# A change to a kernel

A Trainium2 kernel in raw Bass. Each change is traced through the code before it is run; then its result is given, and at the end why.

## The inputs

From the reference program:

~~~python
kernel_name = 'mk_prb_d1_jaxref_r8_6170c3'
~~~

The reference program's inputs, by name, type and shape:

~~~text
L0_attn_x: float32 [4, 1024, 128]
L0_attn_w_attn: float32 [128, 2056]
L0_attn_w_proj: float32 [1024, 128]
L0_attn_ln_w: float32 [64]
L0_ffn_ln_g: float32 [128]
L0_ffn_ln_b: float32 [128]
L0_ffn_Wr: float32 [128, 7]
L0_ffn_W1: float32 [7, 128, 512]
L0_ffn_W3: float32 [7, 128, 512]
L0_ffn_W2: float32 [7, 512, 128]
L0_ffn_W1s: float32 [128, 512]
L0_ffn_W3s: float32 [128, 512]
L0_ffn_W2s: float32 [512, 128]
~~~

## The kernel

This version passes the check below. Parts that the changes do not touch are left out, as marked.

~~~python
import math
from contextlib import ExitStack
import numpy as np
import concourse.bass as bass
from concourse import mybir
from concourse.alu_op_type import AluOpType as ALU
B, T, C = 4, 1024, 128
NB = 8
NBLK = B * NB
KVH = 8
HD = 64
NE = 7
CAP = 366
SLOT = 384
FF = 512
LAG = 4
GUARD = 1e-15
# ... lines 18 to 24 stand in the diff
UNIT_END = (1, 5, 11, 19)
# ... lines 26 to 36 stand in the diff
        self.engine, self.at = engine, {}
    def wait_ge(self, sem, value):
        if self.at.get(sem.name, 0) < value:
            self.engine.wait_ge(sem, value)
            self.at[sem.name] = value
def step_of(n):
    p, r = divmod(n, 20)
    m = 0 if r < 2 else 1 if r < 6 else 2 if r < 12 else 3
    i = r - UNIT_START[m]
    return p, m, i, 2 * m + i if i < 2 else i - 2
def due(t, offset, first=0, last=31):
    p, r = divmod(t - T0 - offset, 20)
    return p if r == 0 and first <= p <= last else None
def side_jobs(t):
# ... lines 51 to 72 stand in the diff
        if (p := due(t, at, FIRST_EXPERT, FIRST_EXPERT + 2 * NE - 2)) is not None and (p - FIRST_EXPERT) % 2 == 0:
            jobs.extend((kind, (p - FIRST_EXPERT) // 2, *rest) for kind, *rest in job)
    return jobs
def ring_banks():
    bank, before, last, at = {}, {}, {}, 0
    for t in range(LASTT):
        ring = (6, 7) if t < T0 else (5, 6, 7)
        for job in side_jobs(t):
            if job[0] == "down" and job[2] > 0:
                bank[job] = bank["down", job[1], 0]
# ... lines 83 to 85 left out
            before[job] = last.get(bank[job])
            last[bank[job]] = job
    return bank, before
def block_program(nc, x, w_qkv, w_gate, wvT, w_proj, ln_w2, ln_g, ln_b, wr, w1, w3, w2, w1s, w3s, w2s, const,
# ... lines 90 to 93 left out
    v, s, te, g, sy = nc.vector, nc.scalar, nc.tensor, nc.gpsimd, nc.sync
# ... lines 95 to 99 left out
    with ctx:
        def sb(name, cols, dt=f32):
            return ctx.enter_context(nc.sbuf_tensor(name, [128, cols], dt))
# ... lines 103 to 110 left out
        K_ = sb("consts", NCONST)
        ident, utri, ustr, ones = (K_[:, o:o + 128] for o in (C_ID, C_UT, C_US, C_ONE))
        acc = sb("acc", NBLK * C)
        XTh, XTl = sb("XTh", NBLK * 128, f32r), sb("XTl", NBLK * 128, f32r)
        Wh, Wl = sb("Wh", 2048, f32r), sb("Wl", 2048, f32r)
        Wgh, Wgl = sb("Wgh", 8, f32r), sb("Wgl", 8, f32r)
        Wp = sb("Wp", 1024)
        GB = sb("GB", 2)
        WR = sb("WR", 16)
        negG = sb("negG", 256)
        ES, EB = sb("ES", 384), sb("EB", 384)
        gk = sb("gk", 64)
        idx_s, idx_g = sb("idx_s", 64, u32), sb("idx_g", 64, u32)
        SM = sb("SM", 1024)
# ... lines 125 to 132 stand in the diff
            def take(n):
                a = at[0]
                at[0] += n
                assert at[0] <= NU, at
                return U[:, a:a + n]
            return take
        take = carve(0)
        QK = [take(3072) for _ in range(2)]
# ... lines 141 to 153 stand in the diff
        GTe = take(1536)
        take = carve(0)
        W32 = take(2048)
        HL = take(64)
        take = carve(3072)
        RW_ = take(2048)
        wpr = take(1024)
        take = carve(6912)
        XC = [take(1024) for _ in range(2)]
        hT = take(4096)
        W1S, W3S, W2S = take(512), take(512), take(512)
        GT = [take(2048) for _ in range(2)]
        SIL = [take(512) for _ in range(2)]
        Z0 = GT[1][:, 0:896]
        take = carve(EXPERTS)
        hn = take(4096)
        wv_ = take(512)
        P = [ctx.enter_context(nc.psum_tensor(f"P{i}", [128, 512], f32)) for i in range(8)]
        s_c, s_w, s_hd, s_z, s_sc, s_ye, s_out, s_wp, s_ws, s_ew, s_xe, s_hr, s_k1 = sems(
            "s_c s_w s_hd s_z s_sc s_ye s_out s_wp s_ws s_ew s_xe s_hr s_k1")
# ... lines 174 to 176 left out
        s_yg = [sem(f"s_yg{i}") for i in range(NYG)]
        p_xt, p_gate, p_ht, p_rt, p_ca, p_cb, p_sd, p_wv, p_wpe, p_cs, p_hc, p_tt, p_cn = sems(
            "p_xt p_gate p_ht p_rt p_ca p_cb p_sd p_wv p_wpe p_cs p_hc p_tt p_cn")
        p_s, p_av, p_q, p_k, p_proj, p_max, p_fin, p_wp, p_xe, p_up, p_dn = sems(
            "p_s p_av p_q p_k p_proj p_max p_fin p_wp p_xe p_up p_dn")
        a_wg, a_xth, a_ht, a_silu, a_wv, a_wh, a_wp, a_ex, a_hs, a_es, a_e1 = sems(
            "a_wg a_xth a_ht a_silu a_wv a_wh a_wp a_ex a_hs a_es a_e1")
        a_sq, a_qh, a_kh, a_raw, a_v, a_d, a_y, a_ysq, a_yt, a_xet, a_esilu, a_ye = sems(
            "a_sq a_qh a_kh a_raw a_v a_d a_y a_ysq a_yt a_xet a_esilu a_ye")
        v_z, v_wgl, v_st, v_ag, v_rs, v_xc, v_hn, v_xtl, v_gt, v_add, v_wl, v_hl, v_one = sems(
            "v_z v_wgl v_st v_ag v_rs v_xc v_hn v_xtl v_gt v_add v_wl v_hl v_one")
        v_ch, v_lg, v_na, v_z1, v_pre, v_lG, v_hc, v_ng, v_esd, v_es = sems(
            "v_ch v_lg v_na v_z1 v_pre v_lG v_hc v_ng v_esd v_es")
        v_ro, v_oh, v_tot, v_cnt, v_is, v_ig, v_e1, v_gk = sems("v_ro v_oh v_tot v_cnt v_is v_ig v_e1 v_gk")
        v_t, v_mx, v_ql, v_kl, v_cos, v_mred, v_f, v_wp, v_cmb, v_eg = sems(
            "v_t v_mx v_ql v_kl v_cos v_mred v_f v_wp v_cmb v_eg")
        g_hn, g_sin, g_rot, g_sel, g_n1, g_n2 = sems("g_hn g_sin g_rot g_sel g_n1 g_n2")
        BANK, BEFORE = ring_banks()
        def read_out(job):
            kind, i = job[0], job[1]
# ... lines 197 to 203 stand in the diff
                return v_mred, 4 * i + job[2] + 1
            if kind == "fin":
                return a_yt, 2 * i + job[2] + 1
            if kind == "wp":
                return v_wp, 2 * i + job[2] + 1
            if kind == "xe":
                return a_xet, i + 1
            if kind == "up":
# ... lines 212 to 229 left out
        sdn, srr, svv, shf, stm, sgg = ([SM[:, 64 + 32 * n + 16 * i:80 + 32 * n + 16 * i] for i in range(2)]
# ... lines 231 to 236 left out
        def _(eng):
# ... lines 238 to 253 left out
            for i in range(2):
                half = slice(64 * i, 64 * i + 64)
# ... lines 256 to 271 left out
            def load_expert(e, up):
                if up:
# ... lines 274 to 287 left out
            for t in range(LASTT):
                for job in side_jobs(t - 3):
                    if job[0] == "k":
                        u, half = job[1:]
                        cols = slice(512 * half, 512 * half + 512)
                        sp.wait_ge(s_k1, 64 * u)
                        sp.wait_ge(a_kh, 2 * u + half + 1)
                        sy.dma_start(k_d[0, :, cols], Kh[0][64:128, cols].bitcast(f32)).then_inc(s_kd[half], 16)
                        sp.wait_ge(v_kl, 2 * u + half + 1)
                        sy.dma_start(k_d[1, :, cols], Kl[0][64:128, cols].bitcast(f32)).then_inc(s_kd[half], 16)
                        sp.wait_ge(s_kd[half], 32 * (u + 1))
                        for kt in (Kh[0], Kl[0]):
                            sy.dma_start(kt[64:128, cols].bitcast(f32), kt[0:64, cols].bitcast(f32)).then_inc(s_k0[half], 16)
                if (p := due(t, 0)) is not None and p % 2 == 0:
                    u = p // 2
                    sp.wait_ge(p_s, 40 * u)
                    for half in range(2):
                        sp.wait_ge(s_kd[half], 32 * (u + 1))
                    for n, kt in enumerate((Kh[1], Kl[1])):
                        for rows in (slice(0, 64), slice(64, 128)):
                            sy.dma_start(kt[rows, :].bitcast(f32), k_d[n]).then_inc(s_k1, 16)
                if (p := due(t, 5, 0, 30)) is not None:
# ... lines 310 to 320 stand in the diff
                    at = max(FIRST_COMBINE + 3 * (16 * b + 17), 20 * (8 * b + 7) + 54) + 1
                    if t == T0 + at:
                        sp.wait_ge(v_wp, 8 * b + 8)
# ... lines 324 to 333 left out
        def _(eng):
            pe = Passed(eng)
            def bank_of(job):
                last = BEFORE[job]
                if last is not None:
                    pe.wait_ge(*read_out(last))
                elif BANK[job] == 4:
                    pe.wait_ge(v_add, 8)
                elif BANK[job] == 5:
                    pe.wait_ge(v_cnt, 1)
                elif BANK[job] == 6:
# ... lines 345 to 347 left out
                return P[BANK[job]]
            def setup(t):
                for b in range(B):
                    for i in range(2):
                        if t == 24 + 28 * b + 4 * i:
# ... lines 353 to 355 left out
                            for q in range(4):
                                o = 512 * i + 128 * q
                                tr = te.transpose(P[6][:, 128 * q:128 * q + 128], XC[b % 2][:, o:o + 128], ident)
                            tr.then_inc(p_xt, 1)
                    for i in range(2):
                        if t == 32 + 28 * b + i:
                            pe.wait_ge(v_wgl, 1)
                            pe.wait_ge(v_xtl, 2 * b + i + 1)
                            for k in range(NB * b + 4 * i, NB * b + 4 * i + 4):
                                for n, (xt, wg) in enumerate(((XTh, Wgh), (XTh, Wgl), (XTl, Wgh))):
                                    mm = te.matmul(P[5][:, 8 * k:8 * k + 8], xt[:, 128 * k:128 * k + 128], wg[:, :],
# ... lines 367 to 369 left out
                    for i in range(2):
                        if t == 38 + 28 * b + 4 * i:
# ... lines 372 to 376 left out
                            for q in range(4):
                                o = 1024 * b + 512 * i + 128 * q
                                tr = te.transpose(P[7][:, 128 * q:128 * q + 128], hn[:, o:o + 128], ident)
                            tr.then_inc(p_ht, 1)
# ... lines 381 to 399 left out
                for gi in range(8):
                    for half in range(2):
                        if t == min(68 + 24 * gi + 6 * half, 231):
                            pe.wait_ge(v_add, gi)
                            for q in range(2 * half, 2 * half + 2):
                                for f in range(4):
                                    pe.wait_ge(v_gt, 4 * gi + f + 1)
                                    mm = te.matmul(P[4][:, 128 * q:128 * q + 128],
# ... lines 408 to 411 left out
                if t == 135:
                    pe.wait_ge(s_wp, 96)
                    for hh in range(2):
# ... lines 415 to 418 left out
                        half = slice(64 * hh, 64 * hh + 64)
                        for u in range(4):
                            mm = te.matmul(P[6 + hh][:, 64 * u:64 * u + 64], wv_[half, 128 * u:128 * u + 128],
                                           K_[half, C_H:C_H + 64], start=True, stop=True)
                        mm.then_inc(p_wv, 1)
                for i in range(2):
                    if t == 149 + i:
                        wp_v = wpr.rearrange("p (h a n) -> p a h n", a=2, n=128)
                        half = slice(64 * i, 64 * i + 64)
                        pe.wait_ge(v_hl, 1)
                        pe.wait_ge(a_wv, i + 1)
                        for hh in range(2):
                            mm = te.matmul(P[6 + i][64 * hh:64 * hh + 64, :], HLm[half, :], wp_v[half, hh],
                                           start=True, stop=True)
                        mm.then_inc(p_wpe, 1)
                if t == 151:
                    pe.wait_ge(v_z1, 1)
                    pe.wait_ge(v_lg, 1)
                    te.matmul(P[5][:, 0:256], utri, RW[:, 3, 0:256], start=True, stop=True)
                    te.matmul(P[5][:, 256:512], ones, RW[:, 3, 0:256], start=True, stop=True).then_inc(p_cs, 1)
                if t == 166:
                    pe.wait_ge(v_hc, 1)
                    for i in range(2):
                        tr = te.transpose(P[5][:, 128 * i:128 * i + 128], Hc[:, 128 * i:128 * i + 128], ident)
                    tr.then_inc(p_hc, 1)
                if t == 184:
                    pe.wait_ge(v_oh, 1)
                    pe.wait_ge(a_hs, 1)
                    te.matmul(P[5][:, :], ones, RW_[:, 1536:2048], start=True, stop=True).then_inc(p_tt, 1)
                if t == 186:
                    pe.wait_ge(v_tot, 1)
                    te.matmul(P[5][:, :], ustr, RW_[:, 1536:2048], start=True, stop=True).then_inc(p_cn, 1)
            def side(job):
                kind = job[0]
                if kind == "proj":
                    u, blk = job[1:]
                    o, hu = 1024 * (u // 4) + 128 * blk, u % 4
                    pb = bank_of(job)
                    pe.wait_ge(v_wl, 4)
                    for n, (xt, w) in enumerate(((XTh, Wh), (XTh, Wl), (XTl, Wh))):
# ... lines 459 to 471 stand in the diff
                    qk = QK[u % 2].rearrange("p (k n) -> p k n", k=NB)
                    pb = bank_of(job)
                    pe.wait_ge(g_rot, 8 * u + 4 * half + 4)
                    for q in range(4):
                        tr = te.transpose(pb[:, 128 * q:128 * q + 128], qk[:, 4 * half + q, 256:384], ident)
                    tr.then_inc(p_k, 1)
                elif kind == "max":
                    p, m = job[1:]
# ... lines 480 to 486 stand in the diff
                    p, half = job[1:]
                    pb = bank_of(job)
                    pe.wait_ge(g_n2, p + 1)
                    for q in range(4):
                        o = 512 * half + 128 * q
                        tr = te.transpose(pb[:, 128 * q:128 * q + 128], Y[p % 2][:, o:o + 128], ident)
                    tr.then_inc(p_fin, 1)
                elif kind == "wp":
                    u, half = job[1:]
                    h = 2 * u % 8
                    pb = bank_of(job)
                    pe.wait_ge(a_yt, 4 * u + 4)
                    for q in range(4):
                        o = 512 * half + 128 * q
                        for pp in range(2):
                            mm = te.matmul(pb[:, 128 * q:128 * q + 128], YT[pp][:, o:o + 128],
                                           Wp[:, 128 * (h + pp):128 * (h + pp) + 128], start=pp == 0, stop=pp == 1)
                    mm.then_inc(p_wp, 1)
                elif kind == "xe":
                    e = job[1]
                    pb = bank_of(job)
                    pe.wait_ge(s_xe, 16 * (e + 1))
                    for q in range(3):
                        tr = te.transpose(pb[:, 128 * q:128 * q + 128], XE[:, 128 * q:128 * q + 128], ident)
                    tr.then_inc(p_xe, 1)
                elif kind == "up":
                    e, n = job[1:]
                    w, f = n // 4, n % 4
                    pb = bank_of(job)
                    pe.wait_ge(a_xet, e + 1)
                    pe.wait_ge(s_ew, 48 * (e + 1))
                    te.matmul(pb[:, 0:384], EW[w][:, 128 * f:128 * f + 128], XET, start=True, stop=True).then_inc(p_up, 1)
                else:
                    e, q = job[1:]
                    pb = bank_of(job) if q == 0 else P[BANK[job]]
                    for f in range(4):
                        pe.wait_ge(v_eg, 4 * e + f + 1)
                        mm = te.matmul(pb[:, 128 * q:128 * q + 128], GTe[:, 384 * f + 128 * q:384 * f + 128 * q + 128],
                                       EW[2][:, 128 * f:128 * f + 128], start=f == 0, stop=f == 3)
                    if q == 2:
                        mm.then_inc(p_dn, 1)
            def scores(n):
# ... lines 529 to 538 stand in the diff
                else:
                    pe.wait_ge(s_k1, 64 * (p // 2 + 1))
                if n < NS:
                    pe.wait_ge(a_silu, 32)
                    pe.wait_ge(v_gt, 32)
                else:
                    q, m0, i0, _ = step_of(n - NS)
                    if i0 < 2:
                        pe.wait_ge(v_t, 8 * q + 2 * m0 + i0 + 1)
                    else:
                        pe.wait_ge(a_sq, n - NS + 1)
                te.matmul(P[si][:, 0:cols], Kh[ki][:, 128 * j:128 * j + 128], rq, start=True, stop=False)
                te.matmul(P[si][:, 0:cols], Kl[ki][:, 128 * j:128 * j + 128], rq, start=False, stop=True).then_inc(p_s, 1)
            def values(n):
                p, m, i, j = step_of(n)
# ... lines 554 to 566 stand in the diff
                    for hd in range(2):
                        at = 128 * hd if i == 1 else 256 * hd + 128 * kb
                        o = 256 * (m % 2) + 128 * kb + 64 * hd
                        mm = te.matmul(ob[:, o:o + 64], a_[:, at:at + 128], vt, start=i == kb == hd == 0,
                                       stop=i == 2 * m + 1 and kb == hd == 1)
                mm.then_inc(p_av, 1)
            for t in range(LASTT):
                n = t - T0
                if t < T0:
                    setup(t)
                if 0 <= n < NSTEP:
# ... lines 578 to 585 stand in the diff
            ac.wait_ge(s_w, 64)
            s.activation(Wgh[:, :], WR[:, 8:16], ACT.Copy).then_inc(a_wg, 1)
            def setup(t):
                for b in range(B):
                    for i in range(2):
                        o = 1024 * b + 512 * i
                        if t == 24 + 28 * b + 4 * i:
                            ac.wait_ge(p_xt, 2 * b + i + 1)
                            s.activation(XTh[:, o:o + 512], P[6][:, :], ACT.Copy).then_inc(a_xth, 1)
# ... lines 595 to 603 left out
                if t == 135:
                    for hh in range(2):
                        ac.wait_ge(p_wv, hh + 1)
                        s.activation(W4[:, :, 384 + 64 * hh:448 + 64 * hh],
                                     P[6 + hh][:, 0:256].rearrange("p (u n) -> p u n", u=4), ACT.Copy).then_inc(a_wv, 1)
# ... lines 609 to 611 left out
                if t in (137, 139, 141, 143):
                    o = 256 * (t - 137)
                    ac.wait_ge(a_wv, 2)
                    s.activation(Wh[:, o:o + 512], W32[:, o:o + 512], ACT.Copy).then_inc(a_wh, 1)
                if t in (149, 150):
                    i = t - 149
                    ac.wait_ge(p_wpe, i + 1)
                    s.activation(Wp[:, 512 * i:512 * i + 512], P[6 + i][:, :], ACT.Copy).then_inc(a_wp, 1)
                if t == 167:
                    ac.wait_ge(p_hc, 1)
                    s.activation(Hs, P[5][:, 0:256], ACT.Copy).then_inc(a_hs, 1)
# ... lines 623 to 628 left out
            def decays(p, m):
                un = 4 * p + m
# ... lines 631 to 633 left out
                if un < 3:
# ... lines 635 to 637 left out
                else:
                    ac.wait_ge(v_t, 2 * (un - 3) + 2)
                for k2 in range(2):
                    n = NB * KVH * b + KVH * (2 * m + k2) + h
                    lo, hi = (0, 256) if k2 == 0 else (256, 384)
                    ex = s.activation(D[un % 3][:, lo:hi], HR[:, 256 * m + 128 * k2:256 * m + 256], ACT.Exp,
                                      scale=0.5, bias=negG[:, n:n + 1])
                ex.then_inc(a_d, 1)
            def side(job):
                kind = job[0]
                if kind == "proj":
                    u, blk = job[1:]
                    idx, pb = 8 * u + blk, P[BANK[job]]
                    vt = Vt[u % 2].rearrange("p (k n d) -> p k n d", k=NB, d=64)[:, blk]
# ... lines 652 to 655 left out
                    s.activation(RAW[blk % 2 if u > 0 else 0], pb[:, 0:384], ACT.Copy).then_inc(a_raw, 1)
                    ac.wait_ge(v_one, 2)
                    if u > 1:
                        ac.wait_ge(p_av, 40 * (u - 1))
# ... lines 660 to 673 stand in the diff
                    ac.wait_ge(p_k, 2 * u + half + 1)
                    if u:
                        ac.wait_ge(p_s, 20 * (2 * u - 1))
                    s.activation(Kh[0][:, 512 * half:512 * half + 512], P[BANK[job]][:, :], ACT.Copy).then_inc(a_kh, 1)
                elif kind == "fin":
                    p, half = job[1:]
                    ac.wait_ge(p_fin, 2 * p + half + 1)
                    ac.wait_ge(v_f, 15 * p + 3)
                    s.activation(YT[p % 2][:, 512 * half:512 * half + 512], P[BANK[job]][:, :], ACT.Copy).then_inc(a_yt, 1)
                elif kind == "xe":
# ... lines 684 to 686 left out
                    s.activation(XET, P[BANK[job]][:, 0:384], ACT.Identity, scale=GB[:, 0:1],
                                 bias=GB[:, 1:2]).then_inc(a_xet, 1)
                elif kind == "up" and job[2] < 4:
# ... lines 690 to 692 left out
                    s.activation(GTe[:, 384 * f:384 * f + 384], P[BANK[job]][:, 0:384], ACT.Silu).then_inc(a_esilu, 1)
                elif kind == "down" and job[2] == 2:
# ... lines 695 to 697 left out
                    s.activation(YE, P[BANK[job]][:, 0:384], ACT.Copy).then_inc(a_ye, 1)
            def square(n):
                p, m, i, j = step_of(n)
                b, h, un = p // 8, p % 8, 4 * p + m
                a_, ps = A[n % NA], P[n % NS]
                if n >= NA:
                    q, m0, i0, _ = step_of(n - NA)
                    ac.wait_ge(v_mx, 16 * q + MAXOPS[m0] + max(i0, 1))
                    if m0 == i0 == 0:
                        ac.wait_ge(p_max, 4 * q + 1)
                if i < 2:
                    td = TD[:, 512 * i:512 + 256 * i]
                    ac.wait_ge(v_t, 8 * p + 2 * m + i + 1)
                    if n >= NA:
                        ac.wait_ge(p_av, n - NA + 1)
                    s.activation(a_[:, 0:512 - 256 * i], td, ACT.Square).then_inc(a_sq, 1)
                else:
                    c = ES_AT[m] + 16 * m * b + KVH * j + h
                    ac.wait_ge(v_es, 1)
                    ac.wait_ge(p_s, n + 1)
                    s.activation(a_, ps[:, :], ACT.Square, scale=ES[:, c:c + 1], bias=EB[:, c:c + 1]).then_inc(a_sq, 1)
            for t in range(LASTT):
                n = t - T0
                if t < T0:
                    setup(t)
# ... lines 723 to 737 stand in the diff
                    s.activation(YT[p % 2][:, 0:1008].rearrange("p (n d) -> p n d", d=63),
                                 Y[p % 2].rearrange("p (n d) -> p n d", d=64)[:, :, 0:63], ACT.Square).then_inc(a_ysq, 1)
# ... lines 740 to 761 stand in the diff
                    ve.wait_ge(done, at + 4 + 3 * n)
                    v.scalar_tensor_tensor(res, tmp, 1.5, res, ALU.add, ALU.mult).then_inc(done, 1)
                    yield
            def norms():
                for b in range(B):
                    mv, (var, half, tmp, rs) = norm_small(b)
                    st = SM[:, 256 + 48 * b:304 + 48 * b]
                    for layer in range(2):
# ... lines 770 to 789 left out
                        yield from rsqrt(var, half, tmp, rs, v_rs, 12 * lb + 1)
# ... lines 791 to 798 left out
                        for k in range(NB):
                            nm = v.tensor_scalar(xout[:, 128 * k:128 * k + 128], xin[:, 128 * k:128 * k + 128],
                                                 mv[:, k, 0:1], rs[:, k:k + 1], ALU.subtract, ALU.mult)
# ... lines 802 to 891 left out
            def route():
# ... lines 893 to 941 left out
                for sh in (2, 4, 8, 16, 32):
                    a_, b_ = pf[cur], pf[1 - cur]
# ... lines 944 to 955 left out
                v.tensor_tensor(cnt, cnt, P[5][:, :], ALU.add).then_inc(v_cnt, 1)
                yield
                ve.wait_ge(v_cnt, 1)
# ... lines 959 to 990 left out
                v.tensor_tensor(e1, M12[:, 1], M12[:, 0], ALU.subtract).then_inc(v_e1, 1)
# ... lines 992 to 1004 left out
            def setup(t):
                for b in range(B):
                    for i in range(2):
                        if t == 24 + 28 * b + 4 * i:
                            o = 1024 * b + 512 * i
                            ve.wait_ge(a_xth, 2 * b + i + 1)
                            v.tensor_tensor(XTl[:, o:o + 512], P[6][:, :], XTh[:, o:o + 512].bitcast(f32),
                                            ALU.subtract).then_inc(v_xtl, 1)
# ... lines 1013 to 1022 left out
                for gi in range(8):
                    if t == min(80 + 24 * gi, 231):
                        o = 512 * gi
                        ve.wait_ge(p_sd, gi + 1)
                        v.tensor_tensor(acc[:, o:o + 512], P[4][:, :], acc[:, o:o + 512], ALU.add).then_inc(v_add, 1)
                if t in (138, 140, 142, 144):
                    o = 256 * (t - 138)
                    ve.wait_ge(a_wh, (t - 138) // 2 + 1)
                    v.tensor_tensor(Wl[:, o:o + 512], W32[:, o:o + 512], Wh[:, o:o + 512].bitcast(f32),
                                    ALU.subtract).then_inc(v_wl, 1)
# ... lines 1033 to 1042 left out
            def side(job):
                kind = job[0]
                if kind == "max":
                    p, m = job[1:]
                    ve.wait_ge(p_max, 4 * p + m + 1)
                    v.tensor_reduce(M_[p % 2].rearrange("p (k a) -> p a k", a=2)[:, :, 2 * m:2 * m + 2],
                                    P[BANK[job]][:, :].rearrange("p (a k t) -> p a k t", a=2, k=2), AX,
                                    ALU.max).then_inc(v_mred, 1)
                elif kind == "wp":
# ... lines 1052 to 1054 left out
                    ve.wait_ge(v_add, 8)
                    ve.wait_ge(v_wp, 2 * u + half)
                    ve.wait_ge(v_cmb, added)
                    v.tensor_tensor(acc[:, o:o + 512], P[BANK[job]][:, :], acc[:, o:o + 512], ALU.add).then_inc(v_wp, 1)
                elif kind == "up" and job[2] >= 4:
# ... lines 1060 to 1063 left out
                    v.tensor_tensor(gt, gt, P[BANK[job]][:, 0:384], ALU.mult).then_inc(v_eg, 1)
            def side_after_act(job):
                kind = job[0]
                if kind == "proj":
                    u, blk = job[1:]
                    idx = 8 * u + blk
                    ve.wait_ge(a_v, idx + 1)
                    if u == 1:
# ... lines 1072 to 1090 stand in the diff
                    cols = slice(512 * half, 512 * half + 512)
                    ve.wait_ge(a_kh, 2 * u + half + 1)
                    v.tensor_tensor(Kl[0][:, cols], P[BANK[job]][:, :], Kh[0][:, cols].bitcast(f32),
                                    ALU.subtract).then_inc(v_kl, 1)
            def diagonal(n):
                p, m, i, j = step_of(n)
                if i > 1:
                    return
                un = 4 * p + m
                cols = 512 - 256 * i
                lo, hi = (256, 384) if i else (0, 256)
                td = TD[:, 512 * i:512 * i + cols].rearrange("p (a t) -> p a t", a=2)
                sc = P[n % NS][:, 0:cols].rearrange("p (a t) -> p a t", a=2)
                ve.wait_ge(g_sel, un + 1)
                ve.wait_ge(p_s, n + 1)
                if un > 0:
                    q, m0 = divmod(un - 1, 4)
                    ve.wait_ge(a_sq, 20 * q + UNIT_START[m0] + i + 1)
                v.scalar_tensor_tensor(td, sc, 8.0 * GUARD, bc(D[un % 3][:, lo:hi], 1, 2), ALU.add,
                                       ALU.mult).then_inc(v_t, 1)
            def maxima(n):
# ... lines 1112 to 1118 stand in the diff
                    ve.wait_ge(p_max, un - 2)
                    v.tensor_tensor(run.rearrange("p (a t) -> p a t", a=2)[:, :, 128:256], part,
# ... lines 1121 to 1127 stand in the diff
                    v.tensor_tensor(pr, pr, A[(n - 1) % NA][:, 0:256].rearrange("p (a t) -> p a t", a=2),
                                    ALU.max).then_inc(v_mx, 1)
                elif i > 2:
                    last = i == 2 * m + 1
                    ve.wait_ge(v_mx, at + i - 1)
                    if last:
                        ve.wait_ge(p_max, un - 2)
                    v.tensor_tensor(run if last else PRUN, PRUN, a_, ALU.max).then_inc(v_mx, 1)
            def finish(p):
                i = p % 2
                y3 = Y[i].rearrange("p (n d) -> p n d", d=64)
                ve.wait_ge(a_y, 2 * p + 2)
                ve.wait_ge(v_mred, 4 * p + 4)
                v.scalar_tensor_tensor(sdn[i], M_[i], 1e-6, y3[:, :, 63], ALU.mult, ALU.add).then_inc(v_f, 1)
# ... lines 1142 to 1148 stand in the diff
                yield
# ... lines 1150 to 1156 stand in the diff
            added = projected = 0
            for t in range(LASTT):
                n = t - T0
                if t < 135:
                    next(norming, None)
                if t < T0:
                    if 135 <= t < 173:
                        next(deciding[0], None)
# ... lines 1165 to 1178 stand in the diff
                    k, c = added // 2, added // 2 + 32 * (added % 2)
                    i = added % NYG
                    a_ = acc[:, 128 * k:128 * k + 128]
                    ve.wait_ge(s_yg[i], 16 * (added // NYG + 1))
                    ve.wait_ge(v_gk, 1)
                    ve.wait_ge(v_cmb, added)
                    ve.wait_ge(v_wp, projected)
# ... lines 1186 to 1193 stand in the diff
            def normalise(b):
                mv, (_, _, _, rs) = norm_small(b)
                po.wait_ge(v_xc, b + 1)
                po.wait_ge(v_rs, 12 * (2 * b + 2))
                for k in range(NB):
                    o = 1024 * b + 128 * k
                    nm = g.tensor_scalar(hn[:, o:o + 128], XC[b % 2][:, 128 * k:128 * k + 128], mv[:, k, 0:1],
                                         rs[:, k:k + 1], ALU.subtract, ALU.mult)
# ... lines 1202 to 1204 left out
            def rotate(job):
                u, blk = job[1:]
                idx = 8 * u + blk
                raw = RAW[blk % 2 if u > 0 else 0].rearrange("p (n a d) -> p n a d", a=2, d=32)
                rot = ROT.rearrange("p (n a d) -> p n a d", a=2, d=32)
                qk = QK[u % 2][:, 384 * blk:384 * blk + 384]
                po.wait_ge(a_raw, idx + 1)
                po.wait_ge(s_c, 16)
                po.wait_ge(g_rot, idx)
                for a in range(2):
                    sn = g.tensor_tensor(rot[:, :, a], raw[:, :, 1 - a], bc(sin[:, blk, 32 * a:32 * a + 32], 1, 6), ALU.mult)
# ... lines 1216 to 1218 left out
                g.tensor_tensor(qk, qk, ROT, ALU.add).then_inc(g_rot, 1)
            gathered = 0
            for t in range(LASTT):
                n = t - T0
                for job in side_jobs(t - 2):
                    if job[0] == "proj":
# ... lines 1225 to 1231 left out
                for m, at in ((2, 2), (3, 4), (0, -12), (1, -6)):
                    if (p := due(t, at, 0 if m > 1 else 1)) is not None:
                        un = 4 * p + m
                        dv = D[un % 3].rearrange("p (a n) -> p a n", n=128)[:, 0:3:2]
                        po.wait_ge(a_d, un + 1)
                        g.affine_select(out=dv, in_=dv, pattern=[[0, 2], [1, 128]], compare_op=ALU.is_ge, fill=0.0,
                                        base=0, channel_multiplier=-1).then_inc(g_sel, 1)
                if (p := due(t, 28)) is not None:
# ... lines 1240 to 1246 stand in the diff
                if n >= 0 and n % 2 == 0 and n // 2 < 64:
                    c = n // 2
                    k = c % 32
# ... lines 1250 to 1256 left out
                if n >= FIRST_COMBINE and (n - FIRST_COMBINE) % 3 == 0 and gathered < 64:
                    c, i = gathered // 2 + 32 * (gathered % 2), gathered % NYG
                    po.wait_ge(s_ye, 16 * NE)
                    po.wait_ge(v_ig, 1)
                    po.wait_ge(v_cmb, gathered - NYG + 1)
# ... lines 1262 to 1286 left out
def kernel(**inputs):
    import concourse.bacc as bacc
    from concourse.bass_utils import run_bass_kernel_spmd
# ... lines 1290 to 1318 left out
~~~

## The check

Each version is built for the chip and then run in the instruction-level simulator with its race detector on. The run must end, and the outputs must be finite and agree with the reference within bounds. A version can fail by a data race, a semaphore race, a deadlock, NaN or inf, wrong values, a read of memory that it has not written, or a refusal by the build. The simulator fills memory that was never written with NaN and refuses most reads of bytes that still belong to an earlier tile. The race detector takes semaphore waits and drains, with what follows from them, as order. Queue order serves between TensorE's matmuls and transposes, except in the row-tile case below; on another engine it does not order a compute instruction's write after an earlier compute instruction's read, whatever the distance. It also counts as data races, when nothing orders them, two engines on one PSUM bank and 32-partition quadrant, reads included; two matmuls from different row tiles of one tiling mode into one bank and quadrant; and two Pool instructions in which different Q7 cores both read or both write the same 16 partitions, the cores being counted from each operand's start partition. A wait on an engine's compute instruction covers its earlier compute instructions. Most reads of SBUF or PSUM bytes last written under another tensor's name are refused, padding included.

## Change 1, to the kernel above

~~~diff
--- before.py
+++ after.py
@@ -18,7 +18,7 @@
 CLAMP = 60.0
 C_ID, C_UT, C_US, C_ONE, C_H, C_IM8, C_I384, C_COS, C_SIN = 0, 128, 256, 384, 512, 576, 584, 592, 1104
 NCONST = 1616
-NS, NA, NYG = 2, 7, 4
+NS, NA, NYG = 3, 7, 4
 T0 = 232
 NSTEP = 640
 LASTT = T0 + NSTEP + 60
@@ -26,11 +26,12 @@
 UNIT_START = (0, 2, 6, 12)
 ES_AT = (0, 0, 64, 192)
 MAXOPS = (0, 1, 4, 9)
-FIRST_EXPERT, FIRST_COMBINE = 8, 442
-EXPERT_AT = [(0, [("xe",)])] + [(at, [("up", n)]) for n, at in enumerate((3, 10, 13, 16, 19, 20, 30, 33))] + [
-    (38, [("down", 0), ("down", 1), ("down", 2)])]
-FIRST = {154: ("proj", 0, 0), 158: ("proj", 0, 1), 162: ("proj", 0, 2), 165: ("q", 0, 0), 166: ("proj", 0, 3),
-         170: ("proj", 0, 4), 173: ("q", 0, 1), 174: ("k", 0, 0), 175: ("proj", 0, 5), 179: ("proj", 0, 6),
+FIRST_EXPERT, FIRST_COMBINE = 6, 425
+PROJ_AT = (-38, -33, -32, -29, -27, -24, -22, -20)
+EXPERT_AT = [(33, [("xe",)])] + [(at, [("up", n)]) for n, at in enumerate((36, 37, 38, 39, 40, 50, 54, 57))] + [
+    (59, [("down", 0), ("down", 1), ("down", 2)])]
+FIRST = {154: ("proj", 0, 0), 158: ("proj", 0, 1), 162: ("proj", 0, 2), 166: ("proj", 0, 3),
+         170: ("proj", 0, 4), 173: ("q", 0, 0), 174: ("k", 0, 0), 175: ("proj", 0, 5), 179: ("proj", 0, 6),
          183: ("proj", 0, 7), 188: ("k", 0, 1)}
 class Passed:
     def __init__(self, engine):
@@ -51,22 +52,22 @@
     if t < T0:
         return [FIRST[t]] if t in FIRST else []
     jobs = []
-    for m, at in enumerate((4, 8, 14, 22)):
+    for m, at in enumerate((6, 9, 15, 23)):
         if (p := due(t, at)) is not None:
             jobs.append(("max", p, m))
-    for half, at in enumerate((46, 47)):
+    for half, at in enumerate((44, 45)):
         if (p := due(t, at)) is not None:
             jobs.append(("fin", p, half))
-    for half, at in enumerate((50, 51)):
+    for half, at in enumerate((47, 48)):
         if (p := due(t, at)) is not None and p % 2 == 1:
             jobs.append(("wp", p // 2, half))
-    for m, at in ((2, 1), (3, 5), (0, -11), (1, -5)):
-        if (p := due(t, at, 0 if m > 1 else 1)) is not None:
-            jobs.append(("q", p, m))
-    for half, at in enumerate((-17, -8)):
+    for half, at in enumerate((-8, 1)):
+        if (p := due(t, at, 1 - half)) is not None:
+            jobs.append(("q", p, half))
+    for half, at in enumerate((-18, -9)):
         if (p := due(t, at, 2)) is not None and p % 2 == 0:
             jobs.append(("k", p // 2, half))
-    for blk, at in enumerate((-37, -30, -29, -28, -27, -24, -23, -22)):
+    for blk, at in enumerate(PROJ_AT):
         if (p := due(t, at, 2)) is not None and p % 2 == 0:
             jobs.append(("proj", p // 2, blk))
     for at, job in EXPERT_AT:
@@ -125,8 +126,8 @@
         YG = sb("YG", NYG * 128)
         Kh = [sb(f"Kh{i}", 1024, f32r) for i in range(2)]
         Kl = [sb(f"Kl{i}", 1024, f32r) for i in range(2)]
-        Qt = [sb(f"Qt{i}", 512, f32r) for i in range(3)]
-        NU = 25728
+        Qt = [sb(f"Qt{i}", 512, f32r) for i in range(4)]
+        NU = 25216
         U = sb("U", NU)
         def carve(first):
             at = [first]
@@ -141,13 +142,13 @@
         RAW0, ROT = take(384), take(384)
         Vt = [take(1024) for _ in range(2)]
         A = [take(512) for _ in range(NA)]
-        RUN = [take(512) for _ in range(3)]
+        RUN = [take(512) for _ in range(2)]
         TD = take(768)
         D = [take(384) for _ in range(3)]
         Y = [take(1024) for _ in range(2)]
         YT = [take(1024) for _ in range(2)]
         HR = take(1024)
-        EXPERTS = 21120
+        EXPERTS = 20608
         take = carve(EXPERTS)
         EW = [take(512) for _ in range(3)]
         XE, XET, YE = take(384), take(384), take(384)
@@ -197,7 +198,7 @@
             if kind == "proj":
                 return v_cos, 8 * i + job[2] + 1
             if kind == "q":
-                return v_ql, 4 * i + job[2] + 1
+                return v_ql, 2 * i + job[2] + 1
             if kind == "k":
                 return v_kl, 2 * i + job[2] + 1
             if kind == "max":
@@ -310,11 +311,11 @@
                     load_decay_row(p + 1)
                 for e in range(NE):
                     at = T0 + 20 * (FIRST_EXPERT + 2 * e)
-                    if t == at - 6:
+                    if t == at + 24:
                         load_expert(e, True)
-                    if t == at + 4:
+                    if t == at + 30:
                         load_expert(e, False)
-                    if t == at + 42:
+                    if t == at + 62:
                         sp.wait_ge(a_ye, e + 1)
                         sy.dma_start(ye_v[e], YE.rearrange("p (a c) -> p a c", c=128)).then_inc(s_ye, 16)
                 for b in range(B):
@@ -459,13 +460,13 @@
                         mm = te.matmul(pb[:, :], xt[:, o:o + 128], w[:, 512 * hu:512 * hu + 512], start=n == 0, stop=n == 2)
                     mm.then_inc(p_proj, 1)
                 elif kind == "q":
-                    p, m = job[1:]
+                    p, half = job[1:]
                     u, hu = p // 2, p % 2
                     qk = QK[u % 2].rearrange("p (k n) -> p k n", k=NB)
                     pb = bank_of(job)
-                    pe.wait_ge(g_rot, 8 * u + 2 * m + 2)
-                    for kb in range(2):
-                        tr = te.transpose(pb[:, 128 * kb:128 * kb + 128], qk[:, 2 * m + kb, 128 * hu:128 * hu + 128], ident)
+                    pe.wait_ge(g_rot, 8 * u + 4 * half + 4)
+                    for q in range(4):
+                        tr = te.transpose(pb[:, 128 * q:128 * q + 128], qk[:, 4 * half + q, 128 * hu:128 * hu + 128], ident)
                     tr.then_inc(p_q, 1)
                 elif kind == "k":
                     u, half = job[1:]
@@ -480,7 +481,7 @@
                     pb = bank_of(job)
                     pe.wait_ge(v_mx, 16 * p + MAXOPS[m] + 2 * m + 1)
                     for q in range(4):
-                        src = A[20 * p % NA] if m == 0 and q % 2 == 0 else RUN[(4 * p + m) % 3]
+                        src = A[20 * p % NA] if m == 0 and q % 2 == 0 else RUN[m % 2]
                         tr = te.transpose(pb[:, 128 * q:128 * q + 128], src[:, 128 * q:128 * q + 128], ident)
                     tr.then_inc(p_max, 1)
                 elif kind == "fin":
@@ -529,10 +530,10 @@
                 p, m, i, j = step_of(n)
                 un, ki, si = 4 * p + m, p % 2, n % NS
                 cols = 256 if i == 1 else 512
-                rq = Qt[un % 3][:, :]
+                rq = Qt[un % 4][:, :]
                 if i == 1:
                     rq = rq.rearrange("p (a t) -> p a t", a=2)[:, :, 128:256]
-                pe.wait_ge(v_ql, un + 1)
+                pe.wait_ge(v_ql, 2 * p + m // 2 + 1)
                 if ki == 0:
                     pe.wait_ge(s_k0[0], 32 * (p // 2 + 1))
                     pe.wait_ge(s_k0[1], 32 * (p // 2 + 1))
@@ -554,13 +555,13 @@
                 un, u, hu = 4 * p + m, p // 2, p % 2
                 a_ = A[n % NA]
                 vt = Vt[u % 2].rearrange("p (k n d) -> p k n d", k=NB, d=64)[:, j, hu]
-                ob = P[2 + un // 2 % 2]
+                ob = P[3]
                 if i == 0 and m % 2 == 0:
-                    if un < 4:
+                    if un == 0:
                         pe.wait_ge(a_silu, 32)
                         pe.wait_ge(v_gt, 32)
                     else:
-                        pe.wait_ge(a_y, un // 2 - 1)
+                        pe.wait_ge(a_y, un // 2)
                 pe.wait_ge(a_v, 8 * u + j + 1)
                 pe.wait_ge(a_sq, n + 1)
                 for kb in range(1 if i == 1 else 0, 2):
@@ -578,8 +579,9 @@
                     scores(n)
                 for job in side_jobs(t):
                     side(job)
-                if 0 <= n - LAG < NSTEP:
-                    values(n - LAG)
+                for k in (n - LAG - 1, n - LAG):
+                    if 0 <= k < NSTEP and (k % 20 in (0, 6)) == (k < n - LAG):
+                        values(k)
         @block.scalar
         def _(eng):
             ac = Passed(eng)
@@ -660,14 +662,15 @@
                     s.activation(vt[:, :, 0:63], pb[:, 384:512].rearrange("p (n d) -> p n d", d=64)[:, :, 0:63],
                                  ACT.Copy).then_inc(a_v, 1)
                 elif kind == "q":
-                    p, m = job[1:]
-                    un, pb = 4 * p + m, P[BANK[job]]
-                    ac.wait_ge(p_q, un + 1)
-                    if un >= 3:
-                        last = un - 3
-                        ac.wait_ge(p_s, 20 * (last // 4) + UNIT_END[last % 4] + 1)
-                    for hd in range(2):
-                        cp = s.activation(Qt[un % 3][0:64, 256 * hd:256 * hd + 256], pb[64 * hd:64 * hd + 64, 0:256], ACT.Copy)
+                    p, half = job[1:]
+                    pb = P[BANK[job]]
+                    ac.wait_ge(p_q, 2 * p + half + 1)
+                    if p:
+                        ac.wait_ge(p_s, 20 * (p - 1) + (6 if half == 0 else 20))
+                    for m in (2 * half, 2 * half + 1):
+                        for hd in range(2):
+                            o = 256 * (m % 2)
+                            cp = s.activation(Qt[m][0:64, 256 * hd:256 * hd + 256], pb[64 * hd:64 * hd + 64, o:o + 256], ACT.Copy)
                     cp.then_inc(a_qh, 1)
                 elif kind == "k":
                     u, half = job[1:]
@@ -723,15 +726,18 @@
                 if t == T0:
                     decays(0, 0)
                     decays(0, 1)
+                for k in (n - 2, n - 1):
+                    if 0 <= k < NSTEP and (step_of(k)[2] < 2) == (k == n - 2):
+                        square(k)
                 for i, at in enumerate((10, 24)):
                     if (p := due(t, at)) is not None:
                         ac.wait_ge(p_av, 20 * p + UNIT_END[2 * i + 1] + 1)
                         if p > 1:
                             ac.wait_ge(p_fin, 2 * (p - 2) + 2)
-                        s.activation(Y[p % 2][:, 512 * i:512 * i + 512], P[2 + i][:, :], ACT.Copy).then_inc(a_y, 1)
+                        s.activation(Y[p % 2][:, 512 * i:512 * i + 512], P[3][:, :], ACT.Copy).then_inc(a_y, 1)
                 for job in side_jobs(t - 1):
                     side(job)
-                if (p := due(t, 32)) is not None:
+                if (p := due(t, 31)) is not None:
                     u = p // 2
                     ac.wait_ge(g_n1, p + 1)
                     ac.wait_ge(p_wp, 2 * u)
@@ -740,22 +746,21 @@
                 for m, at in ((2, 2), (3, 4), (0, -12), (1, -6)):
                     if (p := due(t, at, 0 if m > 1 else 1)) is not None:
                         decays(p, m)
-                if 0 <= n < NSTEP:
-                    square(n)
         @block.vector
         def _(eng):
             ve = Passed(eng)
             v.memset(Z0, 0.0).then_inc(v_z, 1)
             ve.wait_ge(a_wg, 1)
             v.tensor_tensor(Wgl[:, :], WR[:, 8:16], Wgh[:, :].bitcast(f32), ALU.subtract).then_inc(v_wgl, 1)
-            def rsqrt(val, half, tmp, res, done, at):
+            def rsqrt(val, half, tmp, res, done, at, brief=False):
                 ve.wait_ge(done, at)
                 v.tensor_scalar(res.bitcast(i32), val.bitcast(i32), -0.5, 1597463007.0, ALU.mult, ALU.add).then_inc(done, 1)
                 v.tensor_scalar(half, val, -0.5, None, ALU.mult).then_inc(done, 1)
                 for n in range(3):
                     ve.wait_ge(done, at + (1 if n == 0 else 2 + 3 * n))
                     v.tensor_tensor(tmp, res, res, ALU.mult).then_inc(done, 1)
-                    yield
+                    if not brief:
+                        yield
                     ve.wait_ge(done, at + 3 + 3 * n)
                     v.tensor_tensor(tmp, tmp, half, ALU.mult).then_inc(done, 1)
                     yield
@@ -1072,19 +1077,21 @@
                         ve.wait_ge(p_wpe, 2)
                         ve.wait_ge(s_hd, 32)
                     if u > 1:
-                        ve.wait_ge(p_q, 8 * (u - 1))
+                        ve.wait_ge(p_q, 4 * (u - 1))
                         ve.wait_ge(p_k, 2 * (u - 1))
                     v.tensor_tensor(QK[u % 2].rearrange("p (k n d) -> p k n d", k=NB, d=64)[:, blk],
                                     P[BANK[job]][:, 0:384].rearrange("p (n d) -> p n d", d=64), bc(cos[:, blk], 1, 6),
                                     ALU.mult).then_inc(v_cos, 1)
                 elif kind == "q":
-                    p, m = job[1:]
-                    un, pb = 4 * p + m, P[BANK[job]]
-                    ve.wait_ge(a_qh, un + 1)
-                    for hd in range(2):
-                        cols = slice(256 * hd, 256 * hd + 256)
-                        lo = v.tensor_tensor(Qt[un % 3][64:128, cols], pb[64 * hd:64 * hd + 64, 0:256],
-                                             Qt[un % 3][0:64, cols].bitcast(f32), ALU.subtract)
+                    p, half = job[1:]
+                    pb = P[BANK[job]]
+                    ve.wait_ge(a_qh, 2 * p + half + 1)
+                    for m in (2 * half, 2 * half + 1):
+                        for hd in range(2):
+                            o = 256 * (m % 2)
+                            cols = slice(256 * hd, 256 * hd + 256)
+                            lo = v.tensor_tensor(Qt[m][64:128, cols], pb[64 * hd:64 * hd + 64, o:o + 256],
+                                                 Qt[m][0:64, cols].bitcast(f32), ALU.subtract)
                     lo.then_inc(v_ql, 1)
                 elif kind == "k":
                     u, half = job[1:]
@@ -1112,7 +1119,7 @@
                 p, m, i, j = step_of(n)
                 un = 4 * p + m
                 at = 16 * p + MAXOPS[m]
-                a_, run = A[n % NA], RUN[un % 3]
+                a_, run = A[n % NA], RUN[un % 2]
                 part = a_[:, 0:256].rearrange("p (a t) -> p a t", a=2)
                 ve.wait_ge(a_sq, n + 1)
                 if m == 0 and i == 1:
@@ -1121,7 +1128,7 @@
                                     A[(n - 1) % NA].rearrange("p (a t) -> p a t", a=2)[:, :, 128:256],
                                     ALU.max).then_inc(v_mx, 1)
                 elif i == 2:
-                    ve.wait_ge(v_cnt, 1)
+                    ve.wait_ge(v_add, 8)
                     v.tensor_tensor(PRUN, A[(n - 2) % NA], a_, ALU.max).then_inc(v_mx, 1)
                     ve.wait_ge(v_mx, at + 1)
                     pr = PRUN.rearrange("p (a t) -> p a t", a=2)[:, :, 128:256]
@@ -1142,7 +1149,7 @@
                 yield
                 ve.wait_ge(v_f, 15 * p + 1)
                 v.reciprocal(srr[i], sdn[i]).then_inc(v_f, 1)
-                for _ in range(5):
+                for _ in range(6):
                     yield
                 ve.wait_ge(a_ysq, p + 1)
                 v.tensor_reduce(svv[i], YT[i][:, 0:1008].rearrange("p (n d) -> p n d", d=63), AX, ALU.add).then_inc(v_f, 1)
@@ -1150,7 +1157,7 @@
                 ve.wait_ge(v_f, 15 * p + 3)
                 v.tensor_scalar(svv[i], svv[i], 1.0 / 64, 1e-9, ALU.mult, ALU.add).then_inc(v_f, 1)
                 yield
-                yield from rsqrt(svv[i], shf[i], stm[i], sgg[i], v_f, 15 * p + 4)
+                yield from rsqrt(svv[i], shf[i], stm[i], sgg[i], v_f, 15 * p + 4, True)
             norming = norms()
             deciding = [forget(), route()]
             ending = iter(())
@@ -1165,14 +1172,14 @@
                     if t >= 173:
                         next(deciding[1], None)
                     setup(t)
-                if 0 <= n < NSTEP:
-                    diagonal(n)
+                if 0 <= n - 1 < NSTEP:
+                    diagonal(n - 1)
                 for job in side_jobs(t - 1):
                     side(job)
                     projected += job[0] == "wp"
                 for job in side_jobs(t - 2):
                     side_after_act(job)
-                if (p := due(t, 25)) is not None:
+                if (p := due(t, 26)) is not None:
                     ending = finish(p)
                 next(ending, None)
                 if n >= FIRST_COMBINE + 8 and (n - FIRST_COMBINE) % 3 == 0 and added < 64:
@@ -1186,8 +1193,9 @@
                     v.scalar_tensor_tensor(a_, YG[:, 128 * i:128 * i + 128], gk[:, c:c + 1], a_, ALU.mult,
                                            ALU.add).then_inc(v_cmb, 1)
                     added += 1
-                if 0 <= n - 1 < NSTEP:
-                    maxima(n - 1)
+                for k in (n - 3, n - 2):
+                    if 0 <= k < NSTEP and (step_of(k)[2] < 2) == (k == n - 3):
+                        maxima(k)
         @block.gpsimd
         def _(eng):
             po = Passed(eng)
@@ -1240,7 +1248,7 @@
                     y3 = Y[p % 2].rearrange("p (n d) -> p n d", d=64)
                     po.wait_ge(v_f, 15 * p + 2)
                     g.tensor_tensor(y3, y3, bc(srr[p % 2], 2, 64), ALU.mult).then_inc(g_n1, 1)
-                if (p := due(t, 44)) is not None:
+                if (p := due(t, 41)) is not None:
                     y3 = Y[p % 2].rearrange("p (n d) -> p n d", d=64)
                     po.wait_ge(v_f, 15 * p + 15)
                     g.tensor_tensor(y3, y3, bc(sgg[p % 2], 2, 64), ALU.mult).then_inc(g_n2, 1)
~~~

### Trace

1. The diff, in order.
- `NS` 2→3: score banks P0–P2. `FIRST_EXPERT`, `FIRST_COMBINE`, `PROJ_AT`, `EXPERT_AT` and `FIRST` move jobs.
- `side_jobs`: max, fin, wp and k shift; q becomes two halves per p.
- `Qt` 3→4, `NU` −512, `RUN` 3→2, `EXPERTS` −512.
- `read_out` for q; expert load and store times.
- PE: q transposes four blocks; max reads `RUN[m % 2]`; scores use `Qt[un % 4]`; values use only P3, with a reordered loop.
- ACT: q copy, square delayed, Y copies from P3, ysq at 31.
- DVE: brief rsqrt, q low parts, `RUN[un % 2]`, v_cnt→v_add wait, diagonal and maxima delayed, finish at 26.
- Pool: g_n2 at 41.

2. Layout of U. QK 6144, RAW0/ROT 6912, Vt 8960, A 12544, RUN 13568, TD 14336, D 15488, Y 17536, YT 19584, HR 20608, equal to `EXPERTS`. The expert part ends at 20608+1536+1152+1536 = 24832. hn and wv_ end at 20608+4096+512 = 25216 = `NU`. Qt grows by 512 words and U shrinks by 512, so SBUF use is unchanged.

3. Do the moved buffers meet setup buffers in a new way? W2S is 14080–14592, GT 14592–18688, SIL 18688–19712. HR was 20096–21120, clear of SIL; it is now 19584–20608 and covers the last 128 columns of SIL[1]. D was inside GT[0]; D[0] now starts at 14336, inside W2S. The waits of the first `load_decay_row` and of `decays` for `un < 3` are left out. TD and YT are reached only after p_s, and scores(0) waits `a_silu` 32 and `v_gt` 32, so those are ordered. HR and D[0] stay open on unseen lines.

4. Squares on ACT. At n, k=n−2 runs if its i<2, k=n−1 if i≥2. n=2: square(0); 3: (1); 4: (2); 5: (3),(4); 6: (5); 7: none; 8: (6); 9: (7),(8). Order holds, so `a_sq` counts mean the same. maxima has the same shape one tick later. diagonal(k) runs at k+1, before square(k) needs v_t.

5. Values on PE. k=n−5 runs if k%20 is 0 or 6, otherwise k=n−4. n=4: none; n=5: 0 then 1; n=10: none; n=11: 6 then 7; n=643: 639. Order and count hold, and `p_av` stays monotone.

6. Is one output bank enough? Units m=0,1 fill columns 0–255 and 256–511 of P3, then m=2,3 do. The ACT copy at offset 10 waits `p_av` 20p+6; values(6) waits `a_y` ≥ un//2 = 2p+1. The copy at 24 waits 20p+20 and the next p waits 2p+2. The start flag of m=1 clears bits of the bank, not data, per the Trainium skill's PSUM page, and m=0 has finished accumulating. No two engines meet in P3.

7. Score banks. scores(n) reuses the bank of n−3. If i0<2 it waits on v_t of that diagonal, otherwise on `a_sq` n−2, the last reader. P2 as a fresh bank: n=2 is below NS and takes the silu and gt waits.

8. A slots. For i≥2, square(n) has no p_av wait and overwrites the slot of values(n−7). It waits `p_s` n+1; before scores(n) PE has issued values up to at least n−6. The wait covers them. For DVE's reads, n0=3 with i0=1 waits only the first op at i=2; maxima(4) runs at tick 6, diagonal(7) at tick 8, and square(7) waits for that diagonal before square(10). n0=13: square(20) waits diagonal(20) at tick 21, after maxima(14) at 16. Covered.

9. RUN with two slots still waits `p_max, un - 2`, which covers unit un−3 only; unit un−2 needs un−1. Is it a race? DVE's own max jobs wait `p_max` 4p+m+1 at ticks 7, 10, 16, 24. RUN writes come at 4, 7, 13, 21. m=0 needs m=2 of p−1, waited at −4; m=1 needs m=3 of p−1, waited at 4; m=2 needs m=0 at 7; m=3 needs m=1 at 10. Each wait is earlier in DVE's stream, so the write is ordered.

10. q. `p_q`, `a_qh` and `v_ql` count two per p. Scores wait 2p+m//2+1. ACT overwrites Qt[0..1] after 20(p−1)+6 scores, and Qt[2..3] after 20p. DVE's lower rows follow a_qh. QK reuse waits 4(u−1), the last half of p=2u−3. Half 1 of p=0 runs at T0+1 and is ready before scores(6); it needs g_rot 8, from blocks issued by t=183.

11. Deadlock. ACT's proj block 0 at 40u−37 waits p_av 40(u−1), issued by PE at 40u−37 through values(40u−41). PE there needs square(40u−41) from ACT tick 40u−40, diagonal(40u−40) from DVE tick 40u−39 and maxima(40u−41) from the same tick. All precede ACT's stall. Over the 40-tick cycle jobs come at most one per tick (0 up, 1 q, 2 proj, 3 max, …, 39 up), so a three-bank ring has time to drain.

12. finish: ops 1 and 2 at 26 and 27, g_n1 at 28, ysq at 31, reduce at 33, next op at 34, rsqrt 35–40 with op 15 at 40; g_n2 at 41, fin at 44 and 45, wp at 47 and 48. The brief form still waits at+3+3n before reading tmp. ysq of p=2u at 40u+31 waits p_wp 2u, issued at 40u+28. No cycle.

13. Experts: loads at +24 and +30, xe 33, up 36–57, down 59, store +62. The previous expert's down falls at +19, before the reload. The last store is at 360+62 = 422, and combine starts at 425. Gathers wait `s_ye`. The final output at 675 is below 700.

14. The maxima wait moved from `v_cnt` to `v_add` 8, whose increment comes from DVE at t=231. It is reached before any step, so it cannot hang.

15. Forecast: the printed code is consistent. The riskiest visible access is the RUN overwrite, closed by `ve.wait_ge(p_max, 4 * p + m + 1)` in DVE's max jobs. What remains is a possible race of the first HR load or first D write with setup data, which no printed line shows. A pass is the likelier outcome.

Verdict before the run: it passes the check (chance of passing: 66 in 100).

### Result

The version failed with a data race.

~~~text
RaceCondition: Single-core race (core 0)
WRITE(U) without proper synchronization with prior op READ(U) which is DVE instruction #362, but this WRITE is only synchronized with DVE instructions through #347. The current op is SDMA packets on HWDGE queue of SP (qSPDynamicHW) engines 0,1,2,3,4,5,6,7,8,9,10,11,12,13,14,15 (#23 on engine 0).
Prior Instruction I-12660 : DVE TensorTensor wait:S[p_cb]>=22 out=[dt.float32@U_set+17152:[[25216, 128], [1, 512]]] in=[dt.float32@U_set+19200:[[25216, 128], [1, 512]], dt.float32@P3_set:[[512, 128], [1, 512]]] op=AluOpType.mult  update:S[v_gt]++1
Current Instruction I-78 :  SP DMACopy wait:S[s_hd]>=32 out=[dt.float32@U_set+19584:[[25216, 128], [1, 1024]]] in=[dt.float32@H_d_set:[[0, 128], [1, 1024]]] queue=qSPDynamicHW mode=Copy oob_is_err=True cce_op=AluOpType.bypass single_packet=False ant_dge_precooked=True  update:S[s_hr]+=16
~~~

## Trying a fix

Step 3 found it: HR's first load (I-78, 19584–20608) crosses the end of SIL[1] (19200–19712), which I-12660 reads. HR must start past 19712; expert buffers have 384 spare words. Shifting 256 also returns D[0] to GT[0]. HR's tail needs dead words: wv_, not hn.

~~~diff
--- before.py
+++ after.py
@@ -144,4 +144,5 @@
         A = [take(512) for _ in range(NA)]
         RUN = [take(512) for _ in range(2)]
+        take(256)
         TD = take(768)
         D = [take(384) for _ in range(3)]
@@ -150,5 +151,5 @@
         HR = take(1024)
         EXPERTS = 20608
-        take = carve(EXPERTS)
+        take = carve(EXPERTS + 256)
         EW = [take(512) for _ in range(3)]
         XE, XET, YE = take(384), take(384), take(384)
@@ -168,6 +169,6 @@
         Z0 = GT[1][:, 0:896]
         take = carve(EXPERTS)
+        wv_ = take(512)
         hn = take(4096)
-        wv_ = take(512)
         P = [ctx.enter_context(nc.psum_tensor(f"P{i}", [128, 512], f32)) for i in range(8)]
         s_c, s_w, s_hd, s_z, s_sc, s_ye, s_out, s_wp, s_ws, s_ew, s_xe, s_hr, s_k1 = sems(
~~~

HR becomes 19840–20864, clear of SIL; D becomes 14592–15744, inside GT[0] as before the change. The expert part ends at 25088, below NU, which stays 25216. HR's first 768 words lie free in setup and its last 256 lie over wv_, last read before p_wv 2; the load is likely ordered behind that through s_hd. Unseen waits on the expert loads remain the main risk, with any fault the first one hid. Chance of passing: 70 in 100.

The patched version passed the check.

The run confirms that with `HR` at 19840–20864, clear of `SIL[1]`, the check passes; the patched version was not run on a chip. The patch cures the fault by layout, adds no wait and gives up no part of the change, only 256 of the 384 spare words. "`wv_`, not `hn`" and the order of the load behind `p_wv` rest partly on left-out lines. No run tested the return of `D[0]` to `GT[0]` alone.

## Why change 1 failed

A buffer may lie on words that another carve uses earlier only if its first write, a load ahead included, is ordered after their last use there; the check counts anything less as a data race. Before the change the layout protected these lines: `HR` at 20096–21120 met no printed setup buffer.

A chip is exposed too: the Trainium skill's architecture page calls unsynced access to the same memory a real hazard.

The trace in hindsight. Step 3 had the exact overlap and left its order "open on unseen lines", which is true but stops short. Step 15 is the one that went wrong: it took the `RUN` overwrite for the riskiest visible access and made a pass the likelier outcome.

The printed code allowed more. The diff moves `HR` onto live data but adds no wait for `v_gt` or any other DVE count to an `HR` load. Passing therefore depended on a wait that the old layout had no need of. The closure by `a_silu` and `v_gt` in step 3 holds only for buffers reached after `scores(0)`, and the first `HR` load is not behind it: I-78 waits for `s_hd` at 32, and the report orders it only after DVE instructions through #347, while the read is #362.

The worry about `D[0]` was not settled by the runs: the first one stopped at the `HR` race, and the patched version moves `D` to 14592–15744, back inside `GT[0]`.

Step 11 is loose in one place: it says jobs come at most one per tick, but `EXPERT_AT` puts three `down` jobs at offset 59, tick 19 of the cycle. They share one bank, so its conclusion is not harmed.

To carry over. When a change shifts buffers of an overlaid arena, recompute each buffer's old and new range against the other carves. Where a buffer newly overlaps data of another carve and no printed wait orders its first write after the last use of that data, treat that as a probable race.
